# A change to a kernel

A Trainium2 kernel in raw Bass. Each change is traced through the code before it is run; then its result is given, and at the end why.

## The inputs

The reference program's inputs, by name, type and shape:

~~~text
x: float32 [2, 64, 256, 256]
L0_conv_img: float32 [2, 3, 512, 512]
L0_conv_w_pos: float32 [32, 64]
L0_conv_w_img: float32 [32, 3]
L0_conv_w_comp: float32 [64]
L1_conv_p1_in_w: float32 [256, 64]
L1_conv_p1_conv_w: float32 [128, 1, 4]
L1_conv_p1_conv_b: float32 [128]
L1_conv_p1_xproj_w: float32 [36, 128]
L1_conv_p1_dt_w: float32 [128, 4]
L1_conv_p1_dt_b: float32 [128]
L1_conv_p1_Alog: float32 [128, 16]
L1_conv_p1_D: float32 [128]
L1_conv_p1_out_w: float32 [64, 128]
L1_conv_p2_in_w: float32 [256, 64]
L1_conv_p2_conv_w: float32 [128, 1, 4]
L1_conv_p2_conv_b: float32 [128]
L1_conv_p2_xproj_w: float32 [36, 128]
L1_conv_p2_dt_w: float32 [128, 4]
L1_conv_p2_dt_b: float32 [128]
L1_conv_p2_Alog: float32 [128, 16]
L1_conv_p2_D: float32 [128]
L1_conv_p2_out_w: float32 [64, 128]
L1_conv_ln1_g: float32 [64]
L1_conv_ln1_b: float32 [64]
L1_conv_ln2_g: float32 [64]
L1_conv_ln2_b: float32 [64]
L2_conv_w_in: float32 [384, 64]
L2_conv_w_dw: float32 [384, 1, 3, 3]
L2_conv_fft_filter: float32 [384, 1, 1, 8, 5]
L2_conv_w_out: float32 [64, 192]
L3_conv_q_table: float32 [8, 8]
~~~

## The kernel

This version passes the check below. Parts that the changes do not touch are left out, as marked.

~~~python
import math
from contextlib import ExitStack
import numpy as np
import concourse.bass as bass
from concourse import mybir
FP32 = mybir.dt.float32
BF16 = mybir.dt.bfloat16
ALU = mybir.AluOpType
ACT = mybir.ActivationFunctionType
AX = mybir.AxisListType
BN = 512
MATS = ("ident", "pair", "ones64", "rep0", "rep1")
# ... lines 13 to 38 left out
class GroupNorm:
    def __init__(self, nc, ctx, name, bn, pair, ps):
        self.nc, self.bn, self.pair, self.ps = nc, bn, pair, ps
# ... lines 42 to 46 left out
    def dve(self, eng):
        nc, gn, at = self.nc, self.gn, self.stepped
        nc.vector.bn_aggr(gn[:, 0:2], self.bn[:, :, :]).then_inc(at, 1)
        eng.wait_ge(self.summed, 1)
        nc.vector.tensor_copy(gn[:, 2:3], self.ps[:, 0:1]).then_inc(at, 1)
# ... lines 52 to 58 left out
        nc.vector.tensor_scalar(gn[:, 4:5], self.ps[:, 1:2], GN_EPS, None, ALU.add).then_inc(at, 1)
# ... lines 60 to 64 left out
    def pe(self, eng):
        nc = self.nc
        eng.wait_ge(self.stepped, 1)
        nc.tensor.matmul(self.ps[:, 0:1], self.pair, self.gn[:, 0:1], start=True, stop=True).then_inc(self.summed, 1)
        eng.wait_ge(self.stepped, 5)
        nc.tensor.matmul(self.ps[:, 1:2], self.pair, self.gn[:, 3:4], start=True, stop=True).then_inc(self.summed, 1)
# ... lines 71 to 73 left out
def score_maps(nc, dram, fs, H, W, HI, WI):
    P = 128
    B, C, HB = 2, 3, H // P
    KT = HI // P
    WP = W + 4
    D = (-2, 0, 2)
    with ExitStack() as ctx:
        def sb(name, shape, dt=FP32):
            return ctx.enter_context(nc.sbuf_tensor(name, shape, dt))
        def sem(name):
            return ctx.enter_context(nc.semaphore(name))
# ... lines 85 to 97 left out
        edge = [sb(f"edge{i}", [P, WP]) for i in range(2)]
        core = [sb(f"core{i}", [P, W]) for i in range(2)]
# ... lines 100 to 108 left out
        w_in = sem("fs_weights_in")
# ... lines 110 to 132 left out
        OFF = [(dy, dx) for dy in range(3) for dx in range(3)]
# ... lines 134 to 137 left out
        def _(eng):
            for dst, src in ((interp[:, :, :], dram["interp"].rearrange("(t p) w -> p t w", p=P)),
# ... lines 140 to 144 left out
                eng.dma_start(dst, src).then_inc(w_in, 16)
# ... lines 146 to 166 left out
        def _(pe):
            pe.wait_ge(w_in, 96)
# ... lines 169 to 175 left out
            for i in range(B * C):
# ... lines 177 to 186 left out
                for dy in range(3):
                    for hb in range(HB):
                        if rn >= 2:
                            pe.wait_ge(r_copied, rn - 1)
                        at = hb * P + 2 + D[dy]
# ... lines 192 to 197 left out
            for k, (dy, dx) in enumerate(OFF):
                if k >= 2:
                    pe.wait_ge(map_done, k - 1)
                for hb in range(HB):
                    last = nc.tensor.matmul(p_k[k % 2][:, hb * W:(hb + 1) * W], term[1][:, dy, hb * P:(hb + 1) * P],
                                            term[0][:, dx, :], start=True, stop=True)
                last.then_inc(k_ps, 1)
        @block.scalar
        def _(act):
            rn = 0
            for i in range(B * C):
# ... lines 209 to 215 left out
                for dy in range(3):
                    for hb in range(HB):
                        act.wait_ge(r_ps, rn + 1)
                        nc.scalar.activation(r[:, dy, c, b * HB + hb, :], p_r[rn % 2][:, 0:WP], ACT.Copy).then_inc(r_copied, 1)
# ... lines 220 to 228 left out
        def _(dve):
            nc.vector.memset(zero[:, :], 0.0).then_inc(zeroed, 1)
            dve.wait_ge(w_in, 96)
            dve.wait_ge(ab_ps, 1)
            for a in range(2):
                nc.vector.tensor_copy(lin[a][:, :], p_k[a][:, 0:WP])
                nc.vector.tensor_copy(edge[a][:, :], pad_mask[:, :])
# ... lines 236 to 238 left out
            for a, blocks in ((0, (0, 2)), (1, (1, 3))):
                for m in blocks:
                    rows = slice(32 * m, 32 * m + 32)
                    last = nc.vector.tensor_copy(edge[a][rows, :], lin[a][rows, :])
# ... lines 243 to 249 left out
            for a in range(2):
                for d in range(3):
                    at = 2 + D[d]
                    last = nc.vector.tensor_tensor(out=term[a][:, d, :], in0=edge[a][:, at:at + W], in1=core[a][:, :], op=ALU.mult)
# ... lines 254 to 276 left out
            for k, (dy, dx) in enumerate(OFF):
                at = 2 + D[dx]
# ... lines 279 to 281 left out
                nc.vector.tensor_tensor(out=m[:, :, :], in0=q[:, 0, :, :], in1=r[:, dy, 0, :, at:at + W],
# ... lines 283 to 299 left out
        def _(pool):
            pool.wait_ge(q_step, C * C)
            for k, (dy, dx) in enumerate(OFF):
                at = 2 + D[dx]
# ... lines 304 to 306 left out
                nc.gpsimd.tensor_tensor(out=t[:, :, :], in0=q[:, 1, :, :], in1=r[:, dy, 1, :, at:at + W], op=ALU.mult).then_inc(pr_dve, 1)
                if k:
                    pool.wait_ge(pr_pool, k)
                nc.gpsimd.tensor_tensor(out=prods[1][:, :, :], in0=q[:, 2, :, :], in1=r[:, dy, 2, :, at:at + W], op=ALU.mult).then_inc(pr_dve, 1)
                pool.wait_ge(pr_dve, 2 * k + 2)
                nc.gpsimd.tensor_tensor(out=t[:, :, :], in0=t[:, :, :], in1=prods[1][:, :, :], op=ALU.add).then_inc(pr_pool, 1)
def attention_layer(nc, dram, fs, bn0, bn1, L, W, T):
# ... lines 314 to 317 left out
    OFFS = [W * dy + dx for dy in (-2, 0, 2) for dx in (-2, 0, 2)]
    NKS = len(OFFS)
    with ExitStack() as ctx:
        def sb(name, shape, dt=FP32):
            return ctx.enter_context(nc.sbuf_tensor(name, shape, dt))
        def sem(name):
            return ctx.enter_context(nc.semaphore(name))
# ... lines 325 to 338 left out
        p_f = [ctx.enter_context(nc.psum_tensor(f"p_f{i}", [128, T], FP32)) for i in range(2)]
        p_s = ctx.enter_context(nc.psum_tensor("p_s", [128, T], FP32))
        p_a = ctx.enter_context(nc.psum_tensor("p_a", [128, T], FP32))
        w_in = sem("a_weights_in")
# ... lines 343 to 385 left out
        def _(eng):
            eng.dma_start(mats[:, :, :], dram["mats"][:, 0:256].rearrange("p (m d) -> p m d", m=2)).then_inc(w_in, 16)
            eng.dma_start(comp[:, :], dram["comp"]).then_inc(w_in, 16)
            eng.dma_start(fsel_f[:, :, :], dram["fsel"].rearrange("p (k d) -> p k d", k=NKS)).then_inc(w_in, 16)
# ... lines 390 to 428 left out
        def _(pe):
# ... lines 430 to 434 left out
            pe.wait_ge(w_in, 48)
# ... lines 436 to 449 left out
            def step(s):
                pe.wait_ge(f_in[s.par], s.pair * 48 + 48)
                for k in range(NKS):
                    if s.from_(1) or k >= 2:
                        pe.wait_ge(prod_done, s.nth(k, NKS) - 2)
                    halves(p_f[(s.par + k) % 2], fsel[:, k, :], fb[s.par]).then_inc(f_ps, 1)
# ... lines 456 to 467 left out
        def _(act):
            act.wait_ge(w_in, 48)
# ... lines 470 to 495 left out
        def _(dve):
# ... lines 497 to 502 left out
            dve.wait_ge(w_in, 48)
# ... lines 504 to 532 left out
            def statistics(s):
# ... lines 534 to 540 left out
                for j, (a, z) in enumerate(pieces):
                    last = nc.vector.bn_stats(bn1[:, bass.ds(at + j, 1), :], xo[s.par][:, a:z])
                last.then_inc(bn_done, 1)
            def step(s):
# ... lines 545 to 547 left out
                for k in range(NKS):
# ... lines 549 to 552 left out
                    nc.vector.tensor_tensor(out=pr[k][:, :], in0=g[s.par][:, at:at + T], in1=p_f[(s.par + k) % 2][:, :],
# ... lines 554 to 565 left out
        def _(pool):
            def step(s):
                for n, (a, z) in enumerate(PAIRS):
# ... lines 569 to 573 left out
def mamba_layer(nc, dram, bn1, bn2, L, T):
# ... lines 575 to 584 left out
    with ctx:
        def sb(name, shape, dt=FP32):
            return ctx.enter_context(nc.sbuf_tensor(name, shape, dt))
        def sem(name):
            return ctx.enter_context(nc.semaphore(name))
# ... lines 590 to 633 left out
        py = ctx.enter_context(nc.psum_tensor("py", [128, T], FP32))
        w_in = sem("weights_in")
# ... lines 636 to 697 left out
        def whole_run(main):
            around = [None, *TASKS, None]
            for i, t in enumerate(TASKS):
# ... lines 701 to 709 left out
        def _(eng):
            for l in range(2):
                for dst, src in ((w_u[l], dram[f"wu{l}"]),
# ... lines 713 to 719 left out
                    eng.dma_start(dst, src).then_inc(w_in, 16)
            eng.dma_start(mats[:, :, :], dram["mats"].rearrange("p (m d) -> p m d", m=5)).then_inc(w_in, 16)
            eng.dma_start(bsel[:, :, :], dram["bsel"].rearrange("p (q d) -> p q d", q=Q)).then_inc(w_in, 16)
            eng.dma_start(ysel[:, :], dram["ysel"]).then_inc(w_in, 16)
# ... lines 724 to 792 left out
        def _(pe):
# ... lines 794 to 798 left out
            pe.wait_ge(w_in, 16 * N_W)
# ... lines 800 to 906 left out
        def _(act):
            act.wait_ge(w_in, 16 * N_W)
# ... lines 909 to 1049 left out
        def _(dve):
# ... lines 1051 to 1057 left out
            dve.wait_ge(w_in, 16 * N_W)
# ... lines 1059 to 1095 left out
                        a, x = px[(t.par + n) % 2], xs[POOL_X.index(n)]
                        dve.wait_ge(xs_done, t.nth(POOL_X.index(n), NX))
                    else:
                        b, x = dbu[n]
                        a = da_of(t, n)
                        if n in (0, 4, 11, 12):
                            dve.wait_ge(b_ps, t.nth(q, Q))
                        if q == 0:
                            dve.wait_ge(du_in[j], 16 * t.nth())
                        if n or before:
                            dve.wait_ge(scanned, t.nth(n, N) - 1)
                        nc.vector.tensor_tensor(out=x[:, :], in0=b[:, :], in1=du_bc[:, j, :], op=ALU.mult).then_inc(m1_done, 1)
                        dve.wait_ge(m1_done, t.nth(TILED.index(n), NM))
                    dve.wait_ge(da_done, t.nth(DECAYS.index(n), N))
                    if j == 0 and (n >= 8 or t.from_(1)):
                        dve.wait_ge(y_sum, t.nth(q, Q) - 2)
                        dve.wait_ge(st_done, t.nth(q, Q) - 2)
                    nc.vector.tensor_tensor_scan(h[:, n % 8, PAD:T + PAD], a[:, :], x[:, :], state[:, 2 * t.l + t.b, n:n + 1],
                                                 ALU.mult, ALU.add).then_inc(scanned, 1)
                    if before and n == GATE_AT:
                        gate(before)
                    if done is not None and n == STATS_AT:
                        statistics(done)
            whole_run(main)
            gate(LAST)
            statistics(NK - 1)
        @block.gpsimd
        def _(pool):
            def front_du(t):
                pool.wait_ge(dl_done, t.nth())
                pool.wait_ge(u_done, t.nth(1, 2))
                if t.from_(1):
                    pool.wait_ge(m1_done, t.nth(3, NM) - NM)
                nc.gpsimd.tensor_tensor(out=du[:, :], in0=delta[:, :], in1=u[t.par][:, :], op=ALU.mult).then_inc(du_done, 1)
            def back_zn(t):
                pool.wait_ge(rs_done, t.nth(1, 2))
                nc.gpsimd.tensor_tensor(out=zc[:, :], in0=zc[:, :], in1=rs[:, :], op=ALU.mult).then_inc(zn_done, 1)
            def output(k):
                pool.wait_ge(lno_done, 2 * k + 2)
                pool.wait_ge(xr_in, 16 * k + 16)
                nc.gpsimd.tensor_tensor(out=xo[:, :], in0=xo[:, :], in1=xr[:, :], op=ALU.add).then_inc(xo_done, 1)
            def front_x(t, i):
                n = POOL_X[i]
                if i == 0:
                    pool.wait_ge(b_in, 16 * t.nth())
                pool.wait_ge(du_in[n % J], 16 * t.nth())
                if t.from_(1):
                    pool.wait_ge(scanned, t.nth(n, N) - N)
                nc.gpsimd.tensor_tensor(out=xs[i][:, :], in0=du_bc[:, n % J, :], in1=b_bc[:, :], op=ALU.mult).then_inc(xs_done, 1)
            def main(t, before, after, done):
                for n in range(N):
                    q, j = n // J, n % J
                    pool.wait_ge(scanned, t.nth(n, N))
                    if j == 0:
                        pool.wait_ge(c_in[q % 2], 16 * t.nth(q // 2, 2))
                    nc.gpsimd.tensor_tensor(out=h[:, n % 8, 0:T], in0=h[:, n % 8, PAD:T + PAD], in1=c_bc[q % 2][:, :],
                                            op=ALU.mult).then_inc(m2_done, 1)
                    if n in POOL_X_AT:
                        front_x(t, POOL_X_AT[n])
                    if done is not None and n == OUT_AT:
                        output(done)
                    if after and n == DU_AT:
                        front_du(after)
                    if before and n == ZN_AT:
                        back_zn(before)
            front_du(FIRST)
            whole_run(main)
            back_zn(LAST)
            output(NK - 1)
def fft_layer(nc, dram, bn2, bn3, H, W):
    P8 = 8
    NR = H // P8
    NS = 2 * NR
    T = P8 * W
    HT = T // 2
    L = H * W
    NJ = T // 128
    NP = NJ // 2
    OC = 3
    HR = 4
# ... lines 1176 to 1182 stand in the diff
    T_DVE = TAPS[9 - ND:]
    NA = max(len(t) for t in T_ACT)
    NG = NJ // 4
    with ExitStack() as ctx:
        def sb(name, shape, dt=FP32):
            return ctx.enter_context(nc.sbuf_tensor(name, shape, dt))
        def ps(name, cols):
            return ctx.enter_context(nc.psum_tensor(name, [128, cols], FP32))
        def sem(name):
            return ctx.enter_context(nc.semaphore(name))
        mats = sb("f_mats", [128, 2, 128])
        ident, pair = mats[:, 0, :], mats[:, 1, :]
        basis = sb("basis", [128, 2, 128])
        w_in = sb("w_in", [128, OC * 128])
        w_out = sb("w_out", [128, 2, 64])
        filt = sb("filt", [128, 2, OC * 128])
        filt_b = sb("filt_b", [128, OC * 128])
        w_dw = sb("w_dw", [128, OC, 9])
        diag = sb("diag", [128, OC, max(N_PE), 128])
        raw = sb("raw", [128, T])
        hn = sb("hn", [128, T])
        ht = [sb(f"ht{i}", [128, 512]) for i in range(2)]
        ft = sb("ft", [128, NG, 512])
        v = [sb(f"v{i}", [128, 2, OC * 128]) for i in range(2)]
        zb = [sb(f"zb{b}", [128, OC, P8 + 2, WP]) for b in range(2)]
        ta = [[sb(f"ta{i}{t}", [128, UC]) for t in range(NA)] for i in range(2)]
        acc = [[sb(f"acc{h}{oc}", [128, UC]) for oc in range(OC)] for h in range(2)]
# ... lines 1210 to 1218 stand in the diff
        ready = sem("f_ready")
        filt_step = sem("filter_step")
        raw_in = sem("raw_in")
        hn_done = sem("hn_done")
        xr_in = sem("fxr_in")
        x_out = sem("x3_out")
        q_ps = sem("turned_in_psum")
        q_done = sem("turned_copied")
        f_ps = sem("freq_pair_in_psum")
        v_done = sem("pair_filtered")
        i_ps = sem("z_in_psum_f")
        zi_done = sem("z_placed")
        carried = sem("rows_carried")
        edge = sem("row_below_cleared")
        pc_ps = sem("pe_tap")
        t_done = sem("act_taps")
        tapped = sem("dve_tap")
        added = sem("act_tap_added")
        ge_done = sem("gelu_done")
        gate_step = sem("first_gate")
        a_done = sem("gated")
        o_ps = sem("out_in_psum")
        xo_done = sem("x3_written")
        bn_done = sem("x3_stats")
        gnorm = GroupNorm(nc, ctx, "f", bn2, pair, p_o)
        block = ctx.enter_context(nc.Block())
        def U(s, u):
            return s * 6 + u if s < NS else NS * 6 + (s - NS) * 3 + u
        def A(s, u):
            n = [len(T_ACT[i % OC]) for i in range(6)]
            return s * sum(n) + sum(n[:u]) if s < NS else NS * sum(n) + (s - NS) * sum(n[:3]) + sum(n[:u])
        def A_back(s, u):
            if s < NS:
                return A(s, u - 2) if u >= 2 else A(s - 1, u + 4)
            if u >= 2:
                return A(s, u - 2)
            return A(s - 1, u + 1) if s > NS else A(s - 1, u + 4)
        def G(s, h):
            return s * 2 + h if s < NS else NS * 2 + (s - NS)
        def O(s, i):
            return s * 2 + i if s <= NS else NS * 2 + 2 + (s - NS - 1)
        def odd(s, u):
            return U(s, u) % 2
        def ahead(eng, sem_, value):
            if value > 0:
                eng.wait_ge(sem_, value)
        def rows_of(s):
            return HR if s < NS else 1
        LOW, HIGH = slice(0, 64), slice(64, 128)
        TICKS = 24
        CONV_AT = {4 * (u - 1) + 1: u for u in range(1, 6)}
        NEXT_AT = 21
        PROJECT_AT = (1, 4)
        WIDEN_AT = {2 * p + 1: p for p in range(NP)}
        BACK_AT = {j + 3: j for j in range(NJ)}
        TURN_AT = {4 * g + 7: g for g in range(NG)}
        FREQ_AT = {4 * g + 9: g for g in range(NG)}
        CARRY_AT, GELU_BACK_AT, GELU_AT = 1, 5, 17
        FILTER_N = {n: p for p, n in enumerate((3, 5, 8, 10, 13, 15, 18, 20))}
        RESIDUAL_N, STATS_N = (3, 7), (4, 8)
        @block.sync
        def _(eng):
            for dst, src in ((mats[:, :, :], dram["mats"][:, 0:256].rearrange("p (m d) -> p m d", m=2)),
                             (basis[:, :, :], dram["basis"].rearrange("p (m d) -> p m d", m=2)),
                             (w_in[:, :], dram["f_win"]), (w_out[:, :, :], dram["f_wout"].rearrange("p (m d) -> p m d", m=2)),
                             (filt[:, 0, :], dram["filt_a"]), (filt_b[:, :], dram["filt_b"]),
                             (w_dw[:, :, :], dram["f_wdw"].rearrange("p (o t) -> p o t", o=OC))):
                eng.dma_start(dst, src).then_inc(weights_in, 16)
            eng.dma_start(raw[:, :], dram["x2"][:, 0:T]).then_inc(raw_in, 16)
            eng.wait_ge(cleared, 1)
            eng.dma_start(xr[LOW, W:T], dram["x2"][LOW, 0:T - W]).then_inc(xr_in, 16)
            eng.dma_start(xr[HIGH, HT + W:T], dram["x2"][HIGH, 0:HT - W]).then_inc(xr_in, 16)
            def load(r):
                eng.wait_ge(hn_done, r)
                eng.dma_start(raw[:, :], dram["x2"][:, bass.ds(r * T, T)]).then_inc(raw_in, 16)
            def store(r):
                eng.wait_ge(xo_done, r * 4 + 4)
                if r == 0:
                    eng.dma_start(dram["x3"][LOW, 0:T - W], xo[LOW, W:T]).then_inc(x_out, 16)
                    eng.dma_start(dram["x3"][HIGH, 0:HT - W], xo[HIGH, HT + W:T]).then_inc(x_out, 16)
                else:
                    eng.dma_start(dram["x3"][LOW, bass.ds(r * T - W, T)], xo[LOW, :]).then_inc(x_out, 16)
                    eng.dma_start(dram["x3"][HIGH, bass.ds(r * T - W - HT, T)], xo[HIGH, :]).then_inc(x_out, 16)
            def residual(r, last=False):
                low, high = (W, HT + W) if last else (T, T)
                eng.dma_start(xr[LOW, 0:low], dram["x2"][LOW, bass.ds(r * T - W, low)]).then_inc(xr_in, 16)
                eng.dma_start(xr[HIGH, 0:high], dram["x2"][HIGH, bass.ds(r * T - W - HT, high)]).then_inc(xr_in, 16)
            def at(r, more=True, last=False):
                if more:
                    load(r + 2)
                store(r)
                residual(r + 1, last)
            load(1)
            at(0)
            for r in range(1, NR - 2):
                at(r)
            at(NR - 2, more=False)
            at(NR - 1, more=False, last=True)
            eng.wait_ge(xo_done, NS * 2 + 4)
            eng.dma_start(dram["x3"][LOW, L - W:L], xo[LOW, 0:W]).then_inc(x_out, 16)
            eng.dma_start(dram["x3"][HIGH, L - W - HT:L], xo[HIGH, 0:HT + W]).then_inc(x_out, 16)
            eng.wait_ge(x_out, 32 * (NR + 1))
        @block.tensor
        def _(pe):
            pe.wait_ge(weights_in, 16 * 7)
            gnorm.pe(pe)
            pe.wait_ge(ready, 1)
            def turn(r, g):
                if g == 0:
                    pe.wait_ge(hn_done, r + 1)
                    ahead(pe, xo_done, r * 4 - 4)
                ahead(pe, q_done, r * (2 * NG) + 2 * g)
                for i in range(4):
                    at = (4 * g + i) * 128
                    last = nc.tensor.transpose(p_q[:, i * 128:(i + 1) * 128], hn[:, at:at + 128], ident)
                last.then_inc(q_ps, 1)
            def to_freq(r, g):
                pe.wait_ge(q_done, r * (2 * NG) + (2 * g + 1))
                for p in range(2):
                    for b in range(2):
                        for o in range(2):
                            at = (2 * p + o) * 128 + 64 * b
                            c = slice((2 * p + b) * 128, (2 * p + b) * 128 + 128)
                            last = nc.tensor.matmul(p_q[64 * o:64 * o + 64, c], ht[g % 2][:, at:at + 64], basis[:, 0, :],
                                                    start=True, stop=True)
                last.then_inc(q_ps, 1)
            def widen(s, row, b, p):
                if p % 2 == 0:
                    pe.wait_ge(q_done, row * (2 * NG) + (2 * (p // 2) + 2))
                ahead(pe, v_done, s * NP + p)
# ... lines 1349 to 1363 stand in the diff
                if u == 0:
                    if s < NS:
                        pe.wait_ge(zi_done, s * NJ + NJ)
                    else:
                        pe.wait_ge(edge, s - NS + 1)
                ahead(pe, tapped, (U(s, u) - 1) * ND)
                n = 2 if rows_of(s) == HR else 1
                for i in range(n):
                    rows = min(2, rows_of(s))
                    for t, (dy, dx) in enumerate(T_PE[oc]):
                        y = h * HR + 2 * i + dy
                        last = nc.tensor.matmul(p_c[odd(s, u)][:, i * 512:i * 512 + rows * W], diag[:, oc, t, :],
                                                zb[b][:, oc, y:y + rows, dx:dx + W],
                                                start=(t == 0), stop=(t == len(T_PE[oc]) - 1))
                last.then_inc(pc_ps, 1)
            def product(parts, i, w):
                c = slice(i * 512, i * 512 + w)
                for b, h in parts:
                    nc.tensor.matmul(p_o[64 * b:64 * b + 64, 0:w], w_out[:, 0, :], ge[h][0][:, c], start=True, stop=False)
                for b, h in parts:
                    last = nc.tensor.matmul(p_o[64 * b:64 * b + 64, 0:w], w_out[64:128, 1, :], ge[h][1][64:128, c],
                                            start=False, stop=True)
                last.then_inc(o_ps, 1)
            def project(s, b, row, i):
                parts = [(b, 0), (1 - b, 1)]
                if s == 0:
                    parts = parts[:1]
                if s == NS:
                    parts = parts[1:]
                if i == 0:
                    pe.wait_ge(a_done, G(s, 0) + 1 if len(parts) == 2 or parts[0][1] == 0 else G(s - 1, 1) + 1)
                    if b == 0 and row is not None:
                        pe.wait_ge(q_done, (row + 1) * (2 * NG) + 2 * NG)
                ahead(pe, xo_done, O(s, i))
                product(parts, i, 512)
            def project_tail(b):
                pe.wait_ge(a_done, G(NS + b, 0) + 1)
                ahead(pe, xo_done, O(NS + 1 + b, 0))
                product([(b, 0)], 0, W)
            def slot(r, b, s, first=False, no_next=False, no_row=False):
                nb, ns = 1 - b, s + 1
                rows_left = r < NR - 1
                for j in range(TICKS):
                    if j in CONV_AT:
                        conv(s, b, CONV_AT[j])
                    if not no_next and j in WIDEN_AT:
                        widen(ns, r + b, nb, WIDEN_AT[j])
                    if not first and j in PROJECT_AT:
                        project(s - 1, nb, r if rows_left else None, PROJECT_AT.index(j))
                    if not no_next:
                        if j in BACK_AT:
                            from_freq(ns, BACK_AT[j])
                        if j == NEXT_AT:
                            conv(ns, nb, 0)
                    if b == 0 and not no_row:
                        if j in TURN_AT:
                            turn(r + 1, TURN_AT[j])
                        if j in FREQ_AT:
                            to_freq(r + 1, FREQ_AT[j])
            for g in range(NG):
                turn(0, g)
                to_freq(0, g)
            for p in range(NP):
                widen(0, 0, 0, p)
                for j in range(2 * p, 2 * p + 2):
                    from_freq(0, j)
            conv(0, 0, 0)
            slot(0, 0, 0, first=True)
            slot(0, 1, 1)
            for r in range(1, NR - 1):
                for b in range(2):
                    slot(r, b, r * 2 + b)
            slot(NR - 1, 0, NS - 2, no_row=True)
            slot(NR - 1, 1, NS - 1, no_next=True)
            for i in range(2):
                project(NS - 1, 1, None, i)
            for i in range(2):
                project(NS, 0, None, i)
            for b in range(2):
                for u in range(OC):
                    conv(NS + b, b, u)
                project_tail(b)
        @block.scalar
        def _(act):
            act.wait_ge(weights_in, 16 * 7)
            gnorm.act(act)
            act.wait_ge(ready, 1)
            def norm(r):
                act.wait_ge(raw_in, r * 16 + 16)
                if r:
                    act.wait_ge(q_ps, r * (2 * NG) - 1)
                nc.scalar.activation(hn[:, :].rearrange("p (j y x) -> p j y x", y=P8, x=16),
                                     raw[:, :].rearrange("p (y j x) -> p j y x", y=P8, x=16), ACT.Identity, bias=gnorm.gn[:, 6:7],
                                     scale=gnorm.gn[:, 5:6]).then_inc(hn_done, 1)
            def copy_ht(r, g):
                act.wait_ge(q_ps, r * (2 * NG) + (2 * g + 1))
                nc.scalar.activation(ht[g % 2][:, :], p_q[:, :], ACT.Copy).then_inc(q_done, 1)
            def copy_ft(r, g):
                act.wait_ge(q_ps, r * (2 * NG) + (2 * g + 2))
                if r:
                    act.wait_ge(f_ps, r * (2 * NP) + (2 * g + 2 - NP))
                nc.scalar.activation(ft[:, g, :], p_q[:, :], ACT.Copy).then_inc(q_done, 1)
            def place(s, b, j):
                act.wait_ge(i_ps, s * NJ + (j + 1))
# ... lines 1468 to 1474 stand in the diff
                if t >= len(T_ACT[oc]):
                    return
                if u == 0 and t == 0:
                    if s < NS:
                        act.wait_ge(zi_done, s * NJ + NJ)
                    else:
                        act.wait_ge(edge, s - NS + 1)
                if s or u >= 2:
                    back = A_back(s, u)
                    h2 = len(T_ACT[(u - 2) % OC if u >= 2 else (u + 4 if s <= NS else u + 1) % OC])
                    act.wait_ge(added, back + min(t + 1, h2))
                n = rows_of(s)
                dy, dx = T_ACT[oc][t]
                y = h * HR + dy
                m = TAPS.index(T_ACT[oc][t])
                nc.scalar.activation(ta[odd(s, u)][t][:, 0:n * W].rearrange("p (y x) -> p y x", y=n), zb[b][:, oc, y:y + n, dx:dx + W],
                                     ACT.Identity, scale=w_dw[:, oc, m:m + 1]).then_inc(t_done, 1)
            def gelu(s, h):
                act.wait_ge(added, A(s, 3 * h + 2) + len(T_ACT[2]))
                if s >= NS:
                    act.wait_ge(o_ps, O(NS - 1, 1) + 1 if s == NS else O(NS + 1, 0) + 1)
                else:
                    ahead(act, o_ps, s * 2 + 2 * h)
                c = slice(0, rows_of(s) * W)
                nc.scalar.activation(ge[h][0][:, c], acc[h][0][:, c], ACT.Gelu)
                nc.scalar.activation(ge[h][1][64:128, c], acc[h][2][0:64, c], ACT.Gelu).then_inc(ge_done, 1)
            def carry(s, b):
                act.wait_ge(pc_ps, U(s, 5) + 1)
                act.wait_ge(tapped, (U(s, 5) + 1) * ND)
                act.wait_ge(t_done, A(s, 5) + len(T_ACT[2]))
                nc.scalar.activation(zb[b][:, :, 0:2, 1:1 + W], zb[b][:, :, P8:P8 + 2, 1:1 + W], ACT.Copy).then_inc(carried, 1)
            def slot(r, b, s, first=False, no_next=False, no_row=False):
                nb, ns = 1 - b, s + 1
                for j in range(TICKS):
                    if j % 4 < NA:
                        tap(s, b, j // 4, j % 4)
                    if not first and j == CARRY_AT:
                        carry(s - 1, nb)
                    if not first and j == GELU_BACK_AT:
                        gelu(s - 1, 1)
                    if j == GELU_AT:
                        gelu(s, 0)
                    if b == 0 and not no_row:
                        if j == 0:
                            norm(r + 1)
                        if j - 1 in TURN_AT:
                            copy_ht(r + 1, TURN_AT[j - 1])
                        if j - 1 in FREQ_AT:
                            copy_ft(r + 1, FREQ_AT[j - 1])
                    if not no_next and j - 1 in BACK_AT:
                        place(ns, nb, BACK_AT[j - 1])
            norm(0)
            for g in range(NG):
                copy_ht(0, g)
                copy_ft(0, g)
            for j in range(NJ):
                place(0, 0, j)
            slot(0, 0, 0, first=True)
            slot(0, 1, 1)
            for r in range(1, NR - 1):
                for b in range(2):
                    slot(r, b, r * 2 + b)
            slot(NR - 1, 0, NS - 2, no_row=True)
            slot(NR - 1, 1, NS - 1, no_next=True)
            carry(NS - 1, 1)
            gelu(NS - 1, 1)
            for b in range(2):
                for u in range(OC):
                    for t in range(NA):
                        tap(NS + b, b, u, t)
                gelu(NS + b, 0)
        @block.vector
        def _(dve):
            for b in range(2):
                nc.vector.memset(zb[b][:, :, :, :], 0.0)
            nc.vector.memset(xr[:, :], 0.0)
            nc.vector.memset(xo[:, :], 0.0).then_inc(cleared, 1)
            gnorm.dve(dve)
            dve.wait_ge(weights_in, 16 * 7)
            nc.vector.tensor_tensor(out=filt[:, 0, :], in0=filt[:, 0, :], in1=filt_b[:, :], op=ALU.add).then_inc(filt_step, 1)
            dve.wait_ge(filt_step, 1)
            nc.vector.tensor_scalar(filt[:, 0, :], filt[:, 0, :], 0.5, None, ALU.mult).then_inc(filt_step, 1)
            dve.wait_ge(filt_step, 2)
            nc.vector.tensor_copy(filt[:, 1, :], filt[:, 0, :])
            for oc in range(OC):
                for t, tap in enumerate(T_PE[oc]):
                    n = TAPS.index(tap)
                    nc.vector.tensor_scalar(diag[:, oc, t, :], ident, w_dw[:, oc, n:n + 1], None, ALU.mult)
            dve.wait_ge(gnorm.done, 1)
            dve.wait_ge(cleared, 1)
            nc.vector.memset(filt_b[:, 0:1], 0.0).then_inc(ready, 1)
            dve.wait_ge(ready, 1)
            def tap(s, b, u, i):
                h, oc = u // OC, u % OC
                n = rows_of(s)
                at = U(s, u) * ND + i
                dy, dx = T_DVE[i]
                y = h * HR + dy
                other = p_c[odd(s, u)][:, 0:n * W].rearrange("p (y x) -> p y x", y=n)
                out = other
                if i == 0:
                    dve.wait_ge(pc_ps, U(s, u) + 1)
                else:
                    dve.wait_ge(tapped, at)
                if i == ND - 1:
                    prev = G(s, h) - 1 if s < NS else G(s - 1, 0) + 1
                    ahead(dve, a_done, prev)
                    out = acc[h][oc][:, 0:n * W].rearrange("p (y x) -> p y x", y=n)
                m = TAPS.index(T_DVE[i])
                nc.vector.scalar_tensor_tensor(out=out, in0=zb[b][:, oc, y:y + n, dx:dx + W], scalar=w_dw[:, oc, m:m + 1],
                                               in1=other, op0=ALU.mult, op1=ALU.add).then_inc(tapped, 1)
            def filter_(s, p):
# ... lines 1587 to 1593 stand in the diff
                return slice(at, at + w)
            def residual(s, r, pos, i):
                if pos == 0 and i == 0:
                    dve.wait_ge(xr_in, r * 32 + 32)
                    ahead(dve, x_out, r * 32)
                    ahead(dve, bn_done, r * 2)
                rows = LOW if s == 0 else slice(0, 128)
                c = place_of(s, pos, i)
                dve.wait_ge(o_ps, O(s, i) + 1)
                nc.vector.tensor_tensor(out=xo[rows, c], in0=p_o[rows, 0:512], in1=xr[rows, c], op=ALU.add).then_inc(xo_done, 1)
            def statistics(s, r, pos, i):
                dve.wait_ge(xo_done, O(s, i) + 1)
                at = pos * HT + i * 512
                n = r * 4 + (2 * pos + i)
                first = r == 0 and i == 0
                if s == 0:
                    parts = [(LOW, n, W if first else 0)]
                elif first and pos == 1:
                    parts = [(LOW, n, 0), (HIGH, 0, W)]
                else:
                    parts = [(slice(0, 128), n, 0)]
                for rows, n, lo in parts:
                    last = nc.vector.bn_stats(bn3[rows, n:n + 1, :], xo[rows, at + lo:at + 512])
                if i == 1:
                    last.then_inc(bn_done, 1)
            def slot(r, b, s, first=False, no_next=False):
                ns = s + 1
                rp = r if b else r - 1
                for n in range(6 * ND):
                    if n in FILTER_N and not no_next:
                        filter_(ns, FILTER_N[n])
                    tap(s, b, n // ND, n % ND)
                    if n in RESIDUAL_N and not first:
                        residual(s - 1, rp, 1 - b, RESIDUAL_N.index(n))
                    if n in STATS_N and not first:
                        statistics(s - 1, rp, 1 - b, STATS_N.index(n))
            for p in range(NP):
                filter_(0, p)
            slot(0, 0, 0, first=True)
            for s in (1, 2, 3):
                slot(s // 2, s % 2, s)
            for r in range(2, NR - 1):
                for b in range(2):
                    slot(r, b, r * 2 + b)
            slot(NR - 1, 0, NS - 2)
            slot(NR - 1, 1, NS - 1, no_next=True)
            for i in range(2):
                residual(NS - 1, NR - 1, 1, i)
                statistics(NS - 1, NR - 1, 1, i)
            dve.wait_ge(xr_in, NR * 32 + 32)
            dve.wait_ge(x_out, NR * 32)
            dve.wait_ge(bn_done, NS)
            for i in range(2):
                c = slice(i * 512, i * 512 + 512)
                dve.wait_ge(o_ps, O(NS, i) + 1)
                nc.vector.tensor_tensor(out=xo[HIGH, c], in0=p_o[HIGH, 0:512], in1=xr[HIGH, c], op=ALU.add).then_inc(xo_done, 1)
                dve.wait_ge(xo_done, O(NS, i) + 1)
                nc.vector.bn_stats(bn3[HIGH, 2 - i:3 - i, :], xo[HIGH, c]).then_inc(bn_done, 1)
            for b in range(2):
                dve.wait_ge(carried, NS - 1 + b)
                nc.vector.memset(zb[b][:, :, 2, :], 0.0).then_inc(edge, 1)
                dve.wait_ge(edge, b + 1)
                for u in range(OC):
                    for i in range(ND):
                        tap(NS + b, b, u, i)
                rows = slice(64 * b, 64 * b + 64)
                c = slice(HT * b, HT * b + W)
                dve.wait_ge(o_ps, O(NS + 1 + b, 0) + 1)
                nc.vector.tensor_tensor(out=xo[rows, c], in0=p_o[rows, 0:W], in1=xr[rows, c], op=ALU.add).then_inc(xo_done, 1)
                dve.wait_ge(xo_done, O(NS + 1 + b, 0) + 1)
                nc.vector.bn_stats(bn3[rows, 4 * NR:4 * NR + 1, :], xo[rows, c]).then_inc(bn_done, 1)
        @block.gpsimd
        def _(pool):
            def sums(s, u):
                h, oc = u // OC, u % OC
                o = odd(s, u)
                c = slice(0, rows_of(s) * W)
                pool.wait_ge(tapped, (U(s, u) + 1) * ND)
                for t in range(len(T_ACT[oc])):
                    pool.wait_ge(t_done, A(s, u) + (t + 1))
                    if t:
                        pool.wait_ge(added, A(s, u) + t)
                    nc.gpsimd.tensor_tensor(out=acc[h][oc][:, c], in0=acc[h][oc][:, c], in1=ta[o][t][:, c], op=ALU.add).then_inc(added, 1)
            def gate(s, h):
                c = slice(0, rows_of(s) * W)
# ... lines 1679 to 1702 left out
            for b in range(2):
                for u in range(OC):
                    sums(NS + b, u)
                gate(NS + b, 0)
def dct_layer(nc, dram, bn3, H, W):
    P8 = 8
    NR = H // P8
    T = P8 * W
    NG = T // 512
    ROUND = 1.5 * 2 ** 23
    with ExitStack() as ctx:
        def sb(name, shape, dt=FP32):
            return ctx.enter_context(nc.sbuf_tensor(name, shape, dt))
        def sem(name):
            return ctx.enter_context(nc.semaphore(name))
# ... lines 1718 to 1721 left out
        x3 = [sb(f"dx{i}", [128, T]) for i in range(3)]
        hn = [sb(f"dh{i}", [128, T]) for i in range(2)]
        tr = [sb(f"dt{i}", [128, 512]) for i in range(2)]
        y = [sb(f"dy{i}", [128, T]) for i in range(2)]
# ... lines 1726 to 1728 left out
        w_in = sem("d_weights_in")
# ... lines 1730 to 1748 left out
        def _(eng):
            eng.dma_start(mats[:, :, :], dram["mats"][:, 0:256].rearrange("p (m d) -> p m d", m=2)).then_inc(w_in, 16)
            eng.dma_start(dct[:, :], dram["dct"]).then_inc(w_in, 16)
            eng.dma_start(qi[:, :], dram["qtab"]).then_inc(w_in, 16)
# ... lines 1753 to 1771 left out
        def _(pe):
            pe.wait_ge(w_in, 48)
# ... lines 1774 to 1800 left out
        def _(act):
            act.wait_ge(w_in, 48)
            gnorm.act(act)
            act.wait_ge(gnorm.done, 1)
            def step(i, par, m):
# ... lines 1806 to 1808 left out
                nc.scalar.activation(hn[par][:, :].rearrange("p (j y x) -> p j y x", y=P8, x=16),
                                     x3[par][:, :].rearrange("p (y j x) -> p j y x", y=P8, x=16), ACT.Identity, bias=gnorm.gn[:, 6:7],
# ... lines 1811 to 1819 left out
        def _(dve):
            gnorm.dve(dve)
            dve.wait_ge(w_in, 48)
            nc.vector.reciprocal(qi[:, :], qi[:, :]).then_inc(q_done, 1)
            dve.wait_ge(q_done, 1)
            def step(i, par, m):
                if i >= 2:
                    dve.wait_ge(y_out[par], m * 16)
                rows = y[par][:, :].rearrange("p (y s x) -> p s y x", y=P8, x=16)
# ... lines 1829 to 1842 left out
def mamba_inputs(w):
    out = {}
    for l, p in enumerate(("p1_", "p2_")):
# ... lines 1846 to 1850 left out
        rows = [np.concatenate([np.broadcast_to(cw[3 - (2 * m + i)], (64, d)) for i in range(2)]) for m in range(2)]
# ... lines 1852 to 1883 left out
    at = (np.arange(n_out) + 0.5) * scale - 0.5
# ... lines 1885 to 1895 left out
def attention_constants(W, WI, ch=32):
# ... lines 1897 to 1906 left out
    rows, first, second = [], [], []
# ... lines 1908 to 1923 left out
def fft_inputs(w_in, w_dw, filt, w_out):
    c2 = w_in.shape[0]
# ... lines 1926 to 1934 left out
    return {"f_win": np.concatenate([w_in[order].T] * 2), "f_wout": wo.reshape(128, -1),
            "filt_a": np.concatenate([fa, fa]), "filt_b": np.concatenate([fb, fb]),
            "f_wdw": w_dw[order, 0].reshape(3, 128, 9).transpose(1, 0, 2).reshape(128, 27)}
def fft_constants():
    m, _, _ = patch_frequencies()
    to = on_pairs(m.T)
    return {"basis": np.concatenate([to, to.T], axis=1)}
# ... lines 1942 to 1952 left out
def launch_arrays(inputs):
# ... lines 1954 to 1958 left out
    data = {"x": x.reshape(CHANNELS, -1), "img": a["img"],
            **attention_inputs(a["w_pos"], a["w_img"], a["w_comp"]), **mamba_inputs(m),
            **fft_inputs(f["w_in"], f["w_dw"], f["fft_filter"], f["w_out"]), **dct_inputs(q["q_table"])}
# ... lines 1962 to 1983 left out
    B, C, H, W = inputs["x"].shape
# ... lines 1985 to 1994 left out
~~~

## The check

Each version is built for the chip and then run in the instruction-level simulator with its race detector on. The run must end, and the outputs must be finite and agree with the reference within bounds. A version can fail by a data race, a semaphore race, a deadlock, NaN or inf, wrong values, a read of memory that it has not written, or a refusal by the build. The simulator fills memory that was never written with NaN and refuses most reads of bytes that still belong to an earlier tile. The race detector takes semaphore waits and drains, with what follows from them, as order. Queue order serves between TensorE's matmuls and transposes, except in the row-tile case below; on another engine it does not order a compute instruction's write after an earlier compute instruction's read, whatever the distance. It also counts as data races, when nothing orders them, two engines on one PSUM bank and 32-partition quadrant, reads included; two matmuls from different row tiles of one tiling mode into one bank and quadrant; and two Pool instructions in which different Q7 cores both read or both write the same 16 partitions, the cores being counted from each operand's start partition. A wait on an engine's compute instruction covers its earlier compute instructions. Most reads of SBUF or PSUM bytes last written under another tensor's name are refused, padding included.

## Change 1, to the kernel above

~~~diff
--- before.py
+++ after.py
@@ -1176,7 +1176,7 @@
     UC = HR * W
     WP = W + 2
     TAPS = [(dy, dx) for dy in range(3) for dx in range(3)]
-    N_PE = (1, 1, 2)
+    N_PE = (1, 2, 2)
     ND = 5
     T_PE = [TAPS[:n] for n in N_PE]
     T_ACT = [TAPS[n:9 - ND] for n in N_PE]
@@ -1210,9 +1210,10 @@
         ge = [[sb(f"ge{h}{i}", [128, UC]) for i in range(2)] for h in range(2)]
         xr = sb("fxr", [128, T])
         xo = sb("fxo", [128, T])
-        p_q, p_i = ps("p_qo", 512), ps("p_i", 512)
+        p_q = ps("p_qo", 512)
         p_o = p_q
-        p_f = ps("p_fr", 1024)
+        p_f = ps("p_fr", 3 * 512).rearrange("p (o c) -> p o c", o=3)
+        p_i = [p_f[:, 2, 0:OC * 128].rearrange("p (o c) -> p o c", o=OC), p_f[:, :, OC * 128:512]]
         p_c = [ps(f"p_c{i}", UC) for i in range(2)]
         weights_in = sem("f_weights_in")
         cleared = sem("f_cleared")
@@ -1349,15 +1350,15 @@
                 c = slice((2 * (p % 2) + b) * 128, (2 * (p % 2) + b) * 128 + 128)
                 for o in range(2):
                     rows = slice(64 * o, 64 * o + 64)
-                    last = nc.tensor.matmul(p_f[:, 512 * o:512 * o + OC * 128], ft[rows, p // 2, c], w_in[rows, :],
+                    last = nc.tensor.matmul(p_f[:, o, 0:OC * 128], ft[rows, p // 2, c], w_in[rows, :],
                                             start=True, stop=True)
                 last.then_inc(f_ps, 1)
             def from_freq(s, j):
                 pe.wait_ge(v_done, s * NP + (j // 2 + 1))
-                ahead(pe, zi_done, s * NJ + j)
+                ahead(pe, zi_done, s * NJ + j - 1)
                 for oc in range(OC):
                     c = slice(oc * 128, (oc + 1) * 128)
-                    last = nc.tensor.matmul(p_i[:, c], v[j // 2 % 2][:, j % 2, c], basis[:, 1, :], start=True, stop=True)
+                    last = nc.tensor.matmul(p_i[j % 2][:, oc, :], v[j // 2 % 2][:, j % 2, c], basis[:, 1, :], start=True, stop=True)
                 last.then_inc(i_ps, 1)
             def conv(s, b, u):
                 h, oc = u // OC, u % OC
@@ -1468,7 +1469,7 @@
                 if j == 0:
                     ahead(act, carried, s - 1)
                 nc.scalar.activation(zb[b][:, :, 2:2 + P8, 1 + j * 16:17 + j * 16],
-                                     p_i[:, 0:OC * 128].rearrange("p (o y x) -> p o y x", o=OC, y=P8),
+                                     p_i[j % 2].rearrange("p o (y x) -> p o y x", y=P8),
                                      ACT.Copy).then_inc(zi_done, 1)
             def tap(s, b, u, t):
                 h, oc = u // OC, u % OC
@@ -1587,7 +1588,7 @@
                 dve.wait_ge(f_ps, s * NP + (p + 1))
                 ahead(dve, i_ps, s * NJ + 2 * p - 2)
                 nc.vector.tensor_tensor(out=v[p % 2][:, :, :],
-                                        in0=p_f[:, :].rearrange("p (o c) -> p o c", o=2)[:, :, 0:OC * 128],
+                                        in0=p_f[:, 0:2, 0:OC * 128],
                                         in1=filt[:, :, :], op=ALU.mult).then_inc(v_done, 1)
             def place_of(s, pos, i, w=512):
                 at = pos * HT + i * 512
~~~

### Trace

1. The hunks, in order.
- `N_PE` goes from (1,1,2) to (1,2,2). This touches `T_PE`, `T_ACT`, `NA`, `diag` and the counts of `t_done` and `added`.
- PSUM layout: the tensor `p_i` is removed and `p_f` grows to 3×512 fp32, three banks called F0, F1, F2 below. `p_i[0]` is F2 columns 0:384. `p_i[1]` is columns 384:512 of F0, F1 and F2.
- `widen` writes `p_f[:, o, 0:384]` for o = 0, 1, which is F0 and F1.
- `from_freq` waits `zi_done` one lower and writes `p_i[j % 2][:, oc, :]`.
- `place` on ScalarE reads `p_i[j % 2]`.
- `filter_` on VectorE reads `p_f[:, 0:2, 0:384]`.

2. Sizes. `FILTER_N` has 8 entries, so NP = 8, NJ = 16, T = 2048, W = 256 and UC = 1024. In banks of 512 fp32, the old total is `p_q` 1 + `p_i` 1 + `p_f` 2 + `p_c` 2×2 = 8. The new total is 1 + 3 + 4 = 8, so it fits. Each matmul output of 128 or 384 columns stays inside one bank. Whether the builder accepts `.rearrange` on the object that `ps` returns is not settled by the printed lines, so no verdict rests on it.

3. `N_PE`. `9 - ND` = 4, so the lengths of `T_ACT` go from (3,3,2) to (3,2,2). `NA` stays 3 and `max(N_PE)` stays 2, so `diag` keeps its shape. The loop over `T_PE[oc]` now also fills `diag[:, 1, 1, :]`, before `ready`. For oc = 1 the PE takes taps 0 and 1, ScalarE takes 2 and 3, and VectorE takes 4 to 8, so all nine are covered once.
Do the `added` waits still match? Per slot n = (3,2,2,3,2,2), a sum of 14.
- s=1, u=0: `back` = A(0,4) = 10 and `h2` = len(T_ACT[1]) = 2. The waits are 11, 12, 12, and unit 4 produces increments 11 and 12.
- u=2: `back` = A(s,0), `h2` = 3, and t runs 0 to 1, so the waits are back+1 and back+2.
- u=3: `back` = A(s,1) and `h2` = 2. The slot `ta[.][2]` was last read by the sums of the previous slot's unit 3, which the wait on later Pool increments covers.
- Tail s=NS+1, u=0: `back` = A(NS,1) and `h2` uses (0+1)%3 = 1, length 2, which agrees.
The counts follow `len(T_ACT[..])` throughout. The body of the Pool loop is partly left out.

4. First reads under the new names. `place(s, b, j)` waits `i_ps >= s*NJ + j + 1`, and `from_freq` j wrote all three `oc` pieces of `p_i[j % 2]` before that increment. `filter_` waits `f_ps` and reads the columns that `widen` wrote. All matmuls into `p_f` have `start=True, stop=True`, so the cleared written-bits harm no open group. No unwritten bytes are read, and the values map as before.

5. The lowered wait, by address. `from_freq` j waits `zi_done >= j - 1` (s=0), meaning places 0 to j−2 are done. Place j−2 is the last reader of `p_i[j % 2]`, so the write-after-read on the same bytes is closed.

6. The lowered wait, by bank. The Trainium skill, page "PSUM — Partial Sum Buffer", states that two engines on one bank and 32-partition quadrant collide even at disjoint columns, and that reads against reads count. All accesses here span 128 partitions. Both halves of `p_i` have columns in F2. The prologue on the PE is `widen(0,0,0,0)`, `from_freq(0,0)`, `from_freq(0,1)`, `widen(0,0,0,1)` and so on.
- `from_freq(0,0)`: waits `v_done >= 1`, and `ahead` of −1 emits nothing. It writes F2 0:384 and raises `i_ps` to 1.
- `place(0,0,0)`: waits `i_ps >= 1` and reads F2 0:384.
- `from_freq(0,1)`: waits `v_done >= 0*NP + (1//2 + 1)` = 1. Then `ahead(pe, zi_done, 0 + 1 - 1)` has value 0, and `if value > 0` emits no wait. It writes F0 384:512, F1 384:512 and, for oc = 2, F2 384:512.

Does anything order place 0 with that third matmul? Place 0 waits only for `i_ps >= 1`, which does not cover `from_freq(0,1)`. The `carried` wait is `ahead(act, carried, -1)`, which emits nothing. In the other direction, `from_freq(0,1)` knows only `v_done >= 1`, and `filter_(0,0)` waits `f_ps >= 1` with `ahead(dve, i_ps, -2)` skipped, which carries nothing from `zi_done`. The old line waited `zi_done >= 1` here, and the hunk removed exactly that order. A ScalarE read and a TensorE write of F2 are therefore unordered, on all four quadrants.

7. Middle and last trips of the same pair. At j=8, the wait is `zi_done >= 7` (places 0 to 6). Place 7 reads `p_i[1]`, including F2 384:512, while `from_freq` 8 writes F2 0:384. At j=15, the wait is `zi_done >= 14`, and place 14 reads F2 0:384 while oc = 2 writes F2 384:512. The gap recurs on every j of every slot.

8. The other users of F0 and F1. `widen(0,0,0,1)` waits `v_done >= 1` and, with p odd, not `q_done`. It writes F0 and F1 0:384 right after `from_freq(0,1)`. Place 1 waits `i_ps >= 2` and reads F0, F1 and F2 384:512. `widen` has no `zi_done` wait, so this is a second unordered pair of PE write and ScalarE read.
`filter_(0,1)` waits `f_ps >= 2`, with `ahead(dve, i_ps, 0)` skipped, and reads F0 and F1. Nothing ties it to place 1, which gives a VectorE read against a ScalarE read in the same banks.
`from_freq(0,1)` against `filter_(0,0)` is closed by `v_done >= 1`. `from_freq(0,3)` against `filter_(0,1)` is closed by `v_done >= 2`.

9. Row tiles. `widen` with o=0 uses rows 0:64 into F0 and o=1 uses rows 64:128 into F1, so the two row tiles keep separate banks. `from_freq` uses all 128 rows, a different tiling mode from `widen`, so the row-tile rule as the check words it does not pair them.

10. Semaphores and progress. The increments of `zi_done`, `i_ps`, `f_ps` and `v_done` are unchanged in number and each has one producing engine. The only altered wait on them is weaker than before, which cannot close a cycle. The `added` and `t_done` waits name values that step 3 shows are reached.

11. Weighing. Space fits at 8 banks, the tap counts agree, and no unwritten bytes are read. The first fault met is the one in step 6: place 0 reading F2 against `from_freq(0,1)` writing F2, in the prologue of `fft_layer`. No semaphore joins the two on any schedule. The pairs of step 8 follow one `widen` later. A refusal at build over the rearranged PSUM views remains a smaller, unconfirmed possibility. The forecast is a data race by PSUM bank conflict.

Verdict before the run: it fails with a data race (chance of passing: 3 in 100).

### Result

The version failed with a data race.

~~~text
PsumBankConflict: PSUM bank conflict (core 0): Activation READ(p_fr) and the earlier PE WRITE(p_fr) both use PSUM bank 3, partitions 0-31, and nothing orders them: the earlier instruction is PE instruction #16354 and engine Activation is only synchronized with PE instructions through #16351.
Prior Instruction I-94860 :  PE Matmult out=[dt.float32@p_fr_set+1408:[[1536, 128], [1, 128]]] in=[dt.float32@basis_set+128:[[256, 128], [1, 128]], dt.float32@v0_set+640:[[768, 128], [1, 128]]] start_tensor_calc=True stop_tensor_calc=True tile_size=(128, 128) tile_position=(0, 0)  update:S[z_in_psum_f]++1
Current Instruction I-106070 : ACT Activation wait:S[z_in_psum_f]>=1 out=[dt.float32@zb0_set+517:[[7740, 128], [2580, 3], [258, 8], [1, 16]]] in=[dt.float32@p_fr_set+1024:[[1536, 128], [1, 384]], 0, 1, 0] func=ActivationFunctionType.Copy  update:S[z_placed]++1
~~~

## Why change 1 failed

Another version passed the same check. Against the failing version (the hunks that bear on the fault; 3 others are left out):

~~~diff
--- before.py
+++ after.py
@@ -1210,10 +1210,9 @@
         ge = [[sb(f"ge{h}{i}", [128, UC]) for i in range(2)] for h in range(2)]
         xr = sb("fxr", [128, T])
         xo = sb("fxo", [128, T])
-        p_q = ps("p_qo", 512)
+        p_q, p_i = ps("p_qo", 512), ps("p_i", 512)
         p_o = p_q
-        p_f = ps("p_fr", 3 * 512).rearrange("p (o c) -> p o c", o=3)
-        p_i = [p_f[:, 2, 0:OC * 128].rearrange("p (o c) -> p o c", o=OC), p_f[:, :, OC * 128:512]]
+        p_f = ps("p_fr", 1024)
         p_c = [ps(f"p_c{i}", UC) for i in range(2)]
         weights_in = sem("f_weights_in")
         cleared = sem("f_cleared")
@@ -1350,33 +1351,39 @@
                 c = slice((2 * (p % 2) + b) * 128, (2 * (p % 2) + b) * 128 + 128)
                 for o in range(2):
                     rows = slice(64 * o, 64 * o + 64)
-                    last = nc.tensor.matmul(p_f[:, o, 0:OC * 128], ft[rows, p // 2, c], w_in[rows, :],
+                    last = nc.tensor.matmul(p_f[:, 512 * o:512 * o + OC * 128], ft[rows, p // 2, c], w_in[rows, :],
                                             start=True, stop=True)
                 last.then_inc(f_ps, 1)
             def from_freq(s, j):
                 pe.wait_ge(v_done, s * NP + (j // 2 + 1))
-                ahead(pe, zi_done, s * NJ + j - 1)
+                ahead(pe, zi_done, s * NJ + j)
                 for oc in range(OC):
                     c = slice(oc * 128, (oc + 1) * 128)
-                    last = nc.tensor.matmul(p_i[j % 2][:, oc, :], v[j // 2 % 2][:, j % 2, c], basis[:, 1, :], start=True, stop=True)
+                    last = nc.tensor.matmul(p_i[:, c], v[j // 2 % 2][:, j % 2, c], basis[:, 1, :], start=True, stop=True)
                 last.then_inc(i_ps, 1)
+            def conv_piece(s, b, u, k):
+                h, oc = u // OC, u % OC
+                if k == 0:
+                    if u == 0:
+                        if s < NS:
+                            pe.wait_ge(zi_done, s * NJ + NJ)
+                        else:
+                            pe.wait_ge(edge, s - NS + 1)
+                    ahead(pe, tapped, (U(s, u) - 1) * ND)
+                n = len(T_PE[oc])
+                i, t = k // n, k % n
+                rows = min(2, rows_of(s))
+                dy, dx = T_PE[oc][t]
+                y = h * HR + 2 * i + dy
+                last = nc.tensor.matmul(p_c[odd(s, u)][:, i * 512:i * 512 + rows * W], diag[:, oc, t, :],
+                                        zb[b][:, oc, y:y + rows, dx:dx + W], start=(t == 0), stop=(t == n - 1))
+                if k == pieces_of(s, oc) - 1:
+                    last.then_inc(pc_ps, 1)
+            def pieces_of(s, oc):
+                return len(T_PE[oc]) * (2 if rows_of(s) == HR else 1)
             def conv(s, b, u):
-                h, oc = u // OC, u % OC
-                if u == 0:
-                    if s < NS:
-                        pe.wait_ge(zi_done, s * NJ + NJ)
-                    else:
-                        pe.wait_ge(edge, s - NS + 1)
-                ahead(pe, tapped, (U(s, u) - 1) * ND)
-                n = 2 if rows_of(s) == HR else 1
-                for i in range(n):
-                    rows = min(2, rows_of(s))
-                    for t, (dy, dx) in enumerate(T_PE[oc]):
-                        y = h * HR + 2 * i + dy
-                        last = nc.tensor.matmul(p_c[odd(s, u)][:, i * 512:i * 512 + rows * W], diag[:, oc, t, :],
-                                                zb[b][:, oc, y:y + rows, dx:dx + W],
-                                                start=(t == 0), stop=(t == len(T_PE[oc]) - 1))
-                last.then_inc(pc_ps, 1)
+                for k in range(pieces_of(s, u % OC)):
+                    conv_piece(s, b, u, k)
             def product(parts, i, w):
                 c = slice(i * 512, i * 512 + w)
                 for b, h in parts:
@@ -1469,7 +1479,7 @@
                 if j == 0:
                     ahead(act, carried, s - 1)
                 nc.scalar.activation(zb[b][:, :, 2:2 + P8, 1 + j * 16:17 + j * 16],
-                                     p_i[j % 2].rearrange("p o (y x) -> p o y x", y=P8),
+                                     p_i[:, 0:OC * 128].rearrange("p (o y x) -> p o y x", o=OC, y=P8),
                                      ACT.Copy).then_inc(zi_done, 1)
             def tap(s, b, u, t):
                 h, oc = u // OC, u % OC
@@ -1588,7 +1598,7 @@
                 dve.wait_ge(f_ps, s * NP + (p + 1))
                 ahead(dve, i_ps, s * NJ + 2 * p - 2)
                 nc.vector.tensor_tensor(out=v[p % 2][:, :, :],
-                                        in0=p_f[:, 0:2, 0:OC * 128],
+                                        in0=p_f[:, :].rearrange("p (o c) -> p o c", o=2)[:, :, 0:OC * 128],
                                         in1=filt[:, :, :], op=ALU.mult).then_inc(v_done, 1)
             def place_of(s, pos, i, w=512):
                 at = pos * HT + i * 512
~~~

The failing version gives both halves of `p_i` columns in the third bank of `p_fr`. `p_i[0]` starts at element 1024, and `p_i[1][:, 2, :]` starts at 1024 + 384 = 1408. These are the offsets of I-106070 and I-94860.

The read is `place(0, 0, 0)`, which waits `z_in_psum_f >= 1` and so knows the PE through #16351. The write is #16354, three matmuls later: oc = 2 of `from_freq(0, 1)`, reading `v0` at 384 + 256 = 640. Its line `ahead(pe, zi_done, s * NJ + j - 1)` has value 0, so `if value > 0` emits no wait.

The deciding rule, in the message and in the Trainium skill, "PSUM — Partial Sum Buffer", is that two engines need an order per bank and quadrant, even at disjoint columns. The original was protected by a separate bank for `p_i` and the wait `s * NJ + j`.

The passing version restores both, with `widen`, `place` and `filter_` back on the separate tensors. This cures the fault, including the trace's second one, `place` against `widen` and `filter_`. The wait alone would leave that second fault open (not run).

A chip is harmed when the accesses overlap: that page reports `PSUM_COLLISION`, status 1004, and wrong read data.

The trace in hindsight. Step 6 decided it, naming the reported pair: place 0 reading F2 against the oc = 2 matmul of `from_freq(0,1)`, with the `zi_done` wait at value 0. One claim is false: step 7 says the gap recurs on every j of every slot, but j = 0 has none. In the prologue no place precedes `from_freq(0, 0)`, and for s > 0 the PE has already passed `pe.wait_ge(zi_done, s * NJ + NJ)` in `conv` of unit 0 of slot s − 1, which covers place 15 of that slot.

The result settles the doubt of step 2: the build accepted `.rearrange` on the result of `ps`. It also confirms the eight-bank fit, and the printed strides of `zb0` (258, 2580) confirm W = 256, which step 2 inferred from the eight entries of `FILTER_N`. Step 3 rested partly on left-out Pool lines. The pairs of step 7 at j = 8 and j = 15 and the pairs of step 8 follow from the code but are not run, since the check stopped at the first conflict.

To carry over. When a PSUM buffer is double-buffered by packing its halves into spare columns of existing banks, map each half to bank and quadrant, and check every relaxed wait against all engines that touch those banks, not only against the same bytes.
